# Output-projection weight staging moved into the probability buffer in attend, and the table loads and preparation of finish spread over its first slots

A Trainium2 kernel in raw Bass, reviewed for correctness before it was run.

## The reference

~~~python
import numpy as np
import jax
import jax.numpy as jnp
def _softmax(x, axis=-1):
    return jax.nn.softmax(x, axis=axis)
def _gelu(x):
    return jax.nn.gelu(x, approximate=True)
def _silu(x):
    return jax.nn.silu(x)
def _sigmoid(x):
    return jax.nn.sigmoid(x)
def _layernorm(x, axis=-1, eps=1e-05):
    m = jnp.mean(x, axis=axis, keepdims=True)
    v = jnp.var(x, axis=axis, keepdims=True)
    return (x - m) / jnp.sqrt(v + eps)
def _scatter_add(tgt, idx, src, axis=0):
    return tgt.at[idx].add(src)
def _segment_sum(src, seg, n):
    return jax.ops.segment_sum(src, seg, n)
kernel_name = 'mk_adaln_d1_jaxref_r4_faec64'
def setup_inputs(seed: int=0):
    np.random.seed(seed)
    _w = jnp.asarray
    def _L0_attn_setup():
        import jax, jax.numpy as jnp
        import numpy as np
        Q_H, KV_H, DIM = (32, 8, 1024)
        HEAD_DIM = DIM // Q_H
        FACTOR = Q_H // KV_H
        BS, SL = (2, 512)
        key = jax.random.key(seed)
        ks = jax.random.split(key, 9)
        s_in = 1.0 / np.sqrt(DIM)
        x = jax.random.normal(ks[0], (BS, SL, DIM), dtype=jnp.float32)
        wq_w = jax.random.uniform(ks[1], (DIM, Q_H * HEAD_DIM), jnp.float32, -s_in, s_in)
        wq_b = jax.random.uniform(ks[2], (Q_H * HEAD_DIM,), jnp.float32, -s_in, s_in)
        wk_w = jax.random.uniform(ks[3], (DIM, KV_H * HEAD_DIM), jnp.float32, -s_in, s_in)
        wk_b = jax.random.uniform(ks[4], (KV_H * HEAD_DIM,), jnp.float32, -s_in, s_in)
        wv_w = jax.random.uniform(ks[5], (DIM, KV_H * HEAD_DIM), jnp.float32, -s_in, s_in)
        wv_b = jax.random.uniform(ks[6], (KV_H * HEAD_DIM,), jnp.float32, -s_in, s_in)
        wo_w = jax.random.uniform(ks[7], (DIM, DIM), jnp.float32, -s_in, s_in)
        wo_b = jax.random.uniform(ks[8], (DIM,), jnp.float32, -s_in, s_in)
        return {'x': x, 'wq_w': wq_w, 'wq_b': wq_b, 'wk_w': wk_w, 'wk_b': wk_b, 'wv_w': wv_w, 'wv_b': wv_b, 'wo_w': wo_w, 'wo_b': wo_b}
    _L0_attn_in = _L0_attn_setup()
    def _L0_ffn_setup():
        import jax, jax.numpy as jnp
        import numpy as np
        LORA_SCALE = 16.0 / jnp.sqrt(16.0)
        TOP_K = 2
        key = jax.random.key(seed)
        k1, k2, k3, k4 = jax.random.split(key, 4)
        B_, S, D, O, E, R = (4, 512, 1024, 1024, 4, 16)
        x = jax.random.normal(k1, (B_, S, D), dtype=jnp.float32)
        router_w = jax.random.normal(k2, (E, D), dtype=jnp.float32) * 0.02
        A = jax.random.normal(k3, (E, R, D), dtype=jnp.float32) * 0.02
        B = jax.random.normal(k4, (O,), dtype=jnp.float32)
        B = jax.random.normal(k4, (E, O, R), dtype=jnp.float32) * 0.02
        return {'x': x, 'router_w': router_w, 'A': A, 'B': B}
    _L0_ffn_in = _L0_ffn_setup()
    _L0_c = _w((lambda *s: np.random.randn(*s).astype(np.float32) * 0.05)(4, 1024))
    _L0_wmod = _w((lambda *s: np.random.randn(*s).astype(np.float32) * 0.05)(1024, 6 * 1024) * 1024 ** (-0.5))
    _d = {'L0_attn_x': _L0_attn_in['x'], 'L0_attn_wq_w': _L0_attn_in['wq_w'], 'L0_attn_wq_b': _L0_attn_in['wq_b'], 'L0_attn_wk_w': _L0_attn_in['wk_w'], 'L0_attn_wk_b': _L0_attn_in['wk_b'], 'L0_attn_wv_w': _L0_attn_in['wv_w'], 'L0_attn_wv_b': _L0_attn_in['wv_b'], 'L0_attn_wo_w': _L0_attn_in['wo_w'], 'L0_attn_wo_b': _L0_attn_in['wo_b'], 'L0_ffn_router_w': _L0_ffn_in['router_w'], 'L0_ffn_A': _L0_ffn_in['A'], 'L0_ffn_B': _L0_ffn_in['B'], 'L0_c': _L0_c, 'L0_wmod': _L0_wmod}
    _x0 = _d['L0_attn_x']
    _d['L0_attn_x'] = jax.random.normal(jax.random.fold_in(jax.random.key(seed), 1), (4, 1024, 1024), dtype=_x0.dtype)
    del _x0
    return _d
def reference(L0_attn_x, L0_attn_wq_w, L0_attn_wq_b, L0_attn_wk_w, L0_attn_wk_b, L0_attn_wv_w, L0_attn_wv_b, L0_attn_wo_w, L0_attn_wo_b, L0_ffn_router_w, L0_ffn_A, L0_ffn_B, L0_c, L0_wmod):
    def _L0_attn_ref(x, wq_w, wq_b, wk_w, wk_b, wv_w, wv_b, wo_w, wo_b):
        import jax, jax.numpy as jnp
        import numpy as np
        Q_H, KV_H, DIM = (32, 8, 1024)
        HEAD_DIM = DIM // Q_H
        FACTOR = Q_H // KV_H
        BS, SL = (2, 512)
        bs, sl, _ = x.shape
        q = (x @ wq_w + wq_b).reshape(bs, sl, Q_H, HEAD_DIM)
        k = (x @ wk_w + wk_b).reshape(bs, sl, KV_H, HEAD_DIM)
        v = (x @ wv_w + wv_b).reshape(bs, sl, KV_H, HEAD_DIM)
        qg = q.reshape(bs, sl, KV_H, FACTOR, HEAD_DIM)
        scale = 1.0 / jnp.sqrt(jnp.asarray(HEAD_DIM, x.dtype))
        attn = jnp.einsum('bqhfd,bkhd->bhfqk', qg, k) * scale
        att = jax.nn.softmax(attn, axis=-1)
        a = jnp.einsum('bhfqk,bkhd->bqhfd', att, v)
        a = a.reshape(bs, sl, DIM)
        return a @ wo_w + wo_b
    def _L0_ffn_ref(x, router_w, A, B):
        import jax, jax.numpy as jnp
        import numpy as np
        LORA_SCALE = 16.0 / jnp.sqrt(16.0)
        TOP_K = 2
        D = x.shape[-1]
        flat = x.reshape(-1, D)
        logits = flat @ router_w.T
        topk_vals, topk_idx = jax.lax.top_k(logits, TOP_K)
        sparse = jnp.full_like(logits, -jnp.inf)
        rows = jnp.arange(logits.shape[0])[:, None]
        sparse = sparse.at[rows, topk_idx].set(topk_vals)
        gates = jax.nn.softmax(sparse, axis=-1)
        mid = jnp.einsum('tf,erf->ter', flat, A)
        all_deltas = jnp.einsum('ter,eor->teo', mid, B) * LORA_SCALE
        delta = jnp.einsum('te,teo->to', gates, all_deltas)
        return delta.reshape(*x.shape[:-1], -1)
    x = L0_attn_x
    mod = (_silu(L0_c) @ L0_wmod).reshape(L0_c.shape[0], 6, 1, -1)
    sa, ca, ga, sb, cb, gb = (mod[:, 0], mod[:, 1], mod[:, 2], mod[:, 3], mod[:, 4], mod[:, 5])
    ga = (2 * (ga >= 0) - 1) * jnp.maximum(jnp.abs(ga), 0.25)
    gb = (2 * (gb >= 0) - 1) * jnp.maximum(jnp.abs(gb), 0.25)
    h = _layernorm(x, axis=-1) * (1 + ca) + sa
    x = x + ga * _L0_attn_ref(h, L0_attn_wq_w, L0_attn_wq_b, L0_attn_wk_w, L0_attn_wk_b, L0_attn_wv_w, L0_attn_wv_b, L0_attn_wo_w, L0_attn_wo_b)
    h = _layernorm(x, axis=-1) * (1 + cb) + sb
    x = x + gb * _L0_ffn_ref(h, L0_ffn_router_w, L0_ffn_A, L0_ffn_B)
    return x
_drawn_inputs = setup_inputs
def setup_inputs(seed=0):
    import zlib
    import numpy as np
    out = dict(_drawn_inputs(seed))
    spreads = {}
    factors = {'L0_attn_wq_w': 8.0,
     'L0_attn_wq_b': 8.0,
     'L0_attn_wk_w': 8.0,
     'L0_attn_wk_b': 64.0,
     'L0_attn_wv_w': 8.0,
     'L0_attn_wv_b': 8.0,
     'L0_attn_wo_w': 8.0,
     'L0_attn_wo_b': 64.0,
     'L0_ffn_router_w': 8.0,
     'L0_ffn_A': 7.579,
     'L0_ffn_B': 7.582}
    for name, (base, spread) in spreads.items():
        noise = np.random.default_rng([zlib.crc32(name.encode()), seed]).standard_normal(out[name].shape)
        drawn = base * np.exp(spread * noise) if base else spread * noise
        out[name] = jnp.asarray(drawn.astype(out[name].dtype))
    for name, factor in factors.items():
        out[name] = (out[name] * factor).astype(out[name].dtype)
    return out
~~~

## The kernel before

This version passed the check below.

Parts that the change does not touch are left out, as marked.

~~~python
from contextlib import ExitStack
import concourse.bass as bass
from concourse import mybir
ALU = mybir.AluOpType
ACT = mybir.ActivationFunctionType
F32 = mybir.dt.float32
F32R = mybir.dt.float32r
BF16 = mybir.dt.bfloat16
AX_X = mybir.AxisListType.X
P = 128
EPS = 1e-5
GATE_FLOOR = 0.25
def is_int(i, value):
    return isinstance(i, int) and i == value
def adaln_block(nc, x, w_q, w_k, w_v, w_o, b_q, b_k, b_v, b_o, lora_in, lora_out, c_t, w_mod, ident_in, earlier_in, out):
    NTOK, D = x.shape
    NB = c_t.shape[2]
    S = NTOK // NB
    KT = D // P
    NKV = w_k.shape[1]
    HD = 32
    REP = D // NKV
    G = NKV // HD
    E = 4
    R = lora_out.shape[0] // E
    BLK = 512
    NBLK = NTOK // BLK
    KVT = NKV // P
    assert S == 2 * BLK and REP * HD == P and KT == 8 and NBLK == 8 and G == 8
    NIT = NB * G
    q_hi_d = nc.dram_tensor("q_hi_d", (NIT, P, S), F32, kind="Internal").ap()
    q_lo_d = nc.dram_tensor("q_lo_d", (NIT, P, S), F32, kind="Internal").ap()
    k_hi_d = nc.dram_tensor("k_hi_d", (NIT * HD, S), F32, kind="Internal").ap()
    k_lo_d = nc.dram_tensor("k_lo_d", (NIT * HD, S), F32, kind="Internal").ap()
    v_d = nc.dram_tensor("v_d", (NIT, P, S // P, HD), F32, kind="Internal").ap()
    att_d = nc.dram_tensor("att_d", (NIT, P, S), F32, kind="Internal").ap()
    mod_raw_d = nc.dram_tensor("mod_raw_d", (4, NB, D), F32, kind="Internal").ap()
    mod_gate_d = nc.dram_tensor("mod_gate_d", (4, NB, D), F32, kind="Internal").ap()
    with ExitStack() as whole:
        def keep(name, shape, dt):
            return whole.enter_context(nc.sbuf_tensor(name, shape, dt))
# ... lines 42 to 48 left out
def project(nc, x, w_q, w_k, w_v, b_q, b_k, b_v, c_t, w_mod, ident_in, ident,
            q_hi_d, q_lo_d, k_hi_d, k_lo_d, v_d, mod_raw_d, mod_gate_d):
    NTOK, D = x.shape
    NB = c_t.shape[2]
    KT = D // P
    NKV = w_k.shape[1]
    KVT = NKV // P
    HD = 32
    G = NKV // HD
    NW = D + 2 * NKV
    BLK = 512
    HALF = 256
    HT = HALF // P
    QG, KG, VG = KT, KVT, BLK // P
    NG = QG + KG + VG
    QK = QG + KG
    SLOTS = 4
    MOD_CHUNKS = 2 * KT
    W_CHUNKS = 2 * KT
    OBANKS = 4
    NBLK = NTOK // BLK
    PREPARE = {-1: [("fetch", 0)], 0: [("stats", 0)], 1: [("norm", 0)], 2: [("turn", 0, 0), ("turn", 0, 1)],
# ... lines 71 to 74 left out
    MODULATE = {-1: [("rows", 0)], 3: [("mod", 0), ("rows", 1)], 11: [("mod", 1)]}
    FIRST = [ev for hf in range(2) for ev in
# ... lines 77 to 93 left out
    with ExitStack() as ctx:
        def sb(name, shape, dt):
            return ctx.enter_context(nc.sbuf_tensor(name, shape, dt))
        def sem(name):
            return ctx.enter_context(nc.semaphore(name))
# ... lines 99 to 126 left out
        t_ps = ctx.enter_context(nc.psum_tensor("t_ps", [P, 2, 512], F32))
        o_ps = ctx.enter_context(nc.psum_tensor("o_ps", [P, OBANKS, 512], F32))
        m_ps = ctx.enter_context(nc.psum_tensor("m_ps", [P, 512], F32))
# ... lines 130 to 158 left out
        with nc.Block() as block:
            @block.sync
            def _(sp):
# ... lines 162 to 165 left out
                sp.dma_start(cs[:, :, :], c_t).then_inc(small_in, 16)
                sp.dma_start(ident[:, :], ident_in).then_inc(small_in, 16)
                sp.dma_start(bias_qk[:, 0:QG], b_q).then_inc(small_in, 16)
                sp.dma_start(bias_qk[:, QG:QK], b_k).then_inc(small_in, 16)
                sp.dma_start(bias_v[:, :], b_v.partition_broadcast(P)).then_inc(small_in, 16)
                fetch(0)
                for ch in range(MOD_CHUNKS):
# ... lines 173 to 234 left out
            @block.scalar
            def _(act):
                act.wait_ge(small_in, 80)
                nc.scalar.activation(ce[:, :, :], cs[:, :, :], ACT.Exp, scale=-1.0).then_inc(c_exp, 1)
                count = [0] * SLOTS
                def weights():
                    for ch in range(W_CHUNKS):
                        slot, kt = ch % SLOTS, ch // 2
                        count[slot] += 16 if ch % 2 == 0 else 32
                        act.wait_ge(stage_in[slot], 16 * MOD_CHUNKS // SLOTS + count[slot])
                        cols = slice(0, D) if ch % 2 == 0 else slice(D, NW)
                        nc.scalar.copy(w_hi[:, kt, cols], stage[:, slot, 0:cols.stop - cols.start])\
                          .then_inc(w_hi_done, 1)
                def do(i, b, par, evs, vec):
                    for ev in evs:
                        if ev[0] == "stats":
                            half = i * 2 + (2 + ev[1])
                            act.wait_ge(stats_done, half + 1)
                            nc.scalar.activation(std[:, :], mv[:, :, 1], ACT.Sqrt, bias=eps[:, 0:1])\
                              .then_inc(std_done, 1)
                        elif ev[0] == "turn":
                            hf, kt = ev[1:]
                            tile = i * (2 * KT) + ((2 + hf) * KT + kt)
                            if kt == 0 and hf == 0 and not is_int(i, -1):
                                act.wait_ge(o_ready, i * NG)
                            act.wait_ge(h_ready, tile + 1)
                            nc.scalar.copy(h_hi[:, 1 - par, kt, hf * HALF:(hf + 1) * HALF], h_f[:, kt % 2, :])\
                              .then_inc(h_hi_done, 1)
                        elif ev[0] == "group" and ev[1] < QK:
                            g = ev[1]
                            act.wait_ge(o_taken, i * NG + (g + 1))
                            act.wait_ge(qk_out[g % 2], i * (32 * QK // 2) + 32 * (g // 2))
                            nc.scalar.copy(o_hi[:, g % 2, :], o_f[:, g % 2, :]).then_inc(o_hi_done, 1)
                do(-1, -1, 1, FIRST, None)
                weights()
                blocks(act, do)
            @block.gpsimd
            def _(pool):
                def weights():
                    for ch in range(W_CHUNKS):
                        slot, kt = ch % SLOTS, ch // 2
                        cols = slice(0, D) if ch % 2 == 0 else slice(D, NW)
                        pool.wait_ge(w_hi_done, ch + 1)
                        nc.gpsimd.tensor_tensor(w_lo[:, kt, cols], stage[:, slot, 0:cols.stop - cols.start],
                                                w_hi[:, kt, cols].bitcast(F32), ALU.subtract).then_inc(w_lo_done, 1)
                def do(i, b, par, evs, vec):
                    for ev in evs:
                        if ev[0] == "turn":
                            hf, kt = ev[1:]
                            tile = i * (2 * KT) + ((2 + hf) * KT + kt)
                            cols = slice(hf * HALF, (hf + 1) * HALF)
                            pool.wait_ge(h_hi_done, tile + 1)
                            nc.gpsimd.tensor_tensor(h_lo[:, 1 - par, kt, cols], h_f[:, kt % 2, :],
                                                    h_hi[:, 1 - par, kt, cols].bitcast(F32), ALU.subtract)\
                              .then_inc(h_lo_done, 1)
                        elif ev[0] == "group" and ev[1] < QK:
                            g = ev[1]
                            pool.wait_ge(o_hi_done, i * QK + (g + 1))
                            nc.gpsimd.tensor_tensor(o_lo[:, g % 2, :], o_f[:, g % 2, :],
                                                    o_hi[:, g % 2, :].bitcast(F32), ALU.subtract)\
# ... lines 295 to 299 left out
            def _(dve):
                nc.vector.memset(eps[:, :], EPS)
                dve.wait_ge(c_exp, 1)
                nc.vector.tensor_scalar(cr[:, :, :], ce[:, :, :], 1.0, None, ALU.add).then_inc(c_step, 1)
                dve.wait_ge(c_step, 1)
                nc.vector.reciprocal(ce[:, :, :], cr[:, :, :]).then_inc(c_step, 1)
                dve.wait_ge(c_step, 2)
                nc.vector.tensor_tensor(cr[:, :, :], cs[:, :, :], ce[:, :, :], ALU.mult).then_inc(c_step, 1)
                dve.wait_ge(c_step, 3)
                nc.vector.tensor_copy(c_rep[:, :, :].rearrange("p k (b r) -> p k b r", b=NB),
                                      cr[:, :, :].unsqueeze(3).broadcast_to([P, KT, NB, 8])).then_inc(c_done, 1)
                def do(i, b, par, evs, vec):
                    for ev in evs:
# ... lines 313 to 333 left out
                        elif ev[0] == "turn":
# ... lines 335 to 347 left out
                            nc.vector.tensor_scalar(h_f[:, kt % 2, :], t_ps[:, kt % 2, 0:HALF],
                                                    scale1[:, kt, bass.ds(at, 1)], shift[:, kt, bass.ds(at, 1)],
                                                    ALU.mult, ALU.add).then_inc(h_ready, 1)
                        elif ev[0] == "group":
                            g = ev[1]
                            dve.wait_ge(o_ready, i * NG + (g + 1))
                            bank = (par * NG + g) % OBANKS
                            if g < QK:
                                if not (is_int(i, 0) and g < 2):
                                    dve.wait_ge(o_lo_done, i * QK + (g - 1))
                                nc.vector.tensor_scalar(o_f[:, g % 2, :], o_ps[:, bank, :], bias_qk[:, g:g + 1],
                                                        None, ALU.add).then_inc(o_taken, 1)
                            else:
                                v = g - QK
                                dve.wait_ge(v_out[v % 2], i * (16 * VG // 2) + 16 * (v // 2))
                                nc.vector.tensor_tensor(v_f[:, v % 2, :], o_ps[:, bank, 0:NKV], bias_v[:, :],
                                                        ALU.add).then_inc(o_taken, 1)
                        elif ev == ("mod", 1):
                            dve.wait_ge(stage_used, vec * (2 * SLOTS) + (MOD_CHUNKS + 2 * SLOTS))
# ... lines 367 to 376 left out
                            dve.wait_ge(row_step, vec * 3 + 3)
                            nc.vector.tensor_tensor(mgate[:, :], mmax[:, :], mmin[:, :], ALU.add).then_inc(row_ready, 1)
                do(-1, -1, 1, FIRST, None)
                blocks(dve, do)
            @block.tensor
            def _(pe):
# ... lines 383 to 390 left out
                def do(i, b, par, evs, vec):
                    for ev in evs:
# ... lines 393 to 422 left out
                        elif ev[0] == "mod":
# ... lines 424 to 426 left out
                            for s in range(SLOTS):
                                pe.wait_ge(stage_in[s], vec * 32 + (stage_base[s] + 16 * (part + 1)))
                                for j in range(4):
                                    last = nc.tensor.matmul(m_ps[32 * j:32 * j + 32, 0:HALF],
# ... lines 431 to 440 left out
def attend(nc, w_o, ident, wo_hi, wo_lo, q_hi_d, q_lo_d, k_hi_d, k_lo_d, v_d, att_d):
    NIT, _, S = q_hi_d.shape
    HD = 32
    REP = P // HD
    KT = w_o.shape[0] // P
    D = w_o.shape[1]
    SCALE = float(HD) ** -0.5
    QW = 512
    NQW = S // QW
    HEADS = REP // NQW
    NPAIR = NIT * REP // HEADS
    NKT = S // P
    STEPS = NKT
    TILES = STEPS * REP
    STACK = 3 * HD
    ROWS = STACK + 3
    QR = 4
    SUMMED = 6
    SUMS = SUMMED - 1
    RAWS = NKT - SUMMED
    LATE_DEN = 3
    DIVIDE = 4
    PIECES = 4
    LATE = 3
    ring = []
    for jj in range(HEADS):
        for t in range(NKT):
            if t == LATE:
                ring.append(("m", jj - 1))
            ring.append(("s", jj, t))
    NRING = len(ring)
    NS = HEADS * NKT
    assert NRING % 2 == 0
    AHEAD = 8
# ... lines 475 to 492 left out
    with ExitStack() as ctx:
        def sb(name, shape, dt):
            return ctx.enter_context(nc.sbuf_tensor(name, shape, dt))
        def ps(name, shape):
            return ctx.enter_context(nc.psum_tensor(name, shape, F32))
        def sem(name):
            return ctx.enter_context(nc.semaphore(name))
# ... lines 500 to 508 left out
        rest2 = sb("rest2", [P, NKT], F32)
        m_parts = sb("m_parts", [P, HEADS, NKT, P], BF16)
        num_sb = sb("num_sb", [P, QW], F32)
        den_t = sb("den_t", [P, QW // 32, 32], F32)
        rden_c = sb("rden_c", [P, QW // 32], F32)
        rden = sb("rden", [P, QW], F32)
        a_sb = sb("a_sb", [P, 2, QW], F32)
        wo_st = sb("wo_st", [P, D], F32)
        st_ps = ps("st_ps", [P, 2, QW])
        s_ps = ps("s_ps", [P, 2, S])
        num_ps = ps("num_ps", [P, QW])
        den_ps = ps("den_ps", [P, QW])
        q_in = [sem(f"q_in{u}") for u in range(QR)]
        k_in = [sem(f"k_in{u}") for u in range(2)]
        v_in = [sem(f"v_in{u}") for u in range(2)]
        wo_in = sem("wo_in")
        wo_hi_done = sem("wo_hi_done")
        wo_lo_done = sem("wo_lo_done")
        consts = sem("consts")
        s_ready = sem("s_ready")
        max_done = sem("max_done")
        m_step = sem("m_step")
# ... lines 531 to 557 left out
        with nc.Block() as block:
            @block.sync
            def _(sp):
# ... lines 561 to 572 left out
                def store(pair, slot):
                    par = slot % 2
                    sp.wait_ge(a_ready, pair + 1)
                    for h in range(NQW):
                        sp.dma_start(att_d.rearrange("i p s -> (i p) s")[bass.ds(pair * (HEADS * HD), HEADS * HD),
                                                                         h * QW:(h + 1) * QW],
                                     a_sb[h * HEADS * HD:(h + 1) * HEADS * HD, par, :]).then_inc(a_out[par], 16)
                load_k(0, 0)
                load_q(0, 0)
                load_q(1, 1)
                load_v(0, 0)
                load_q(2, 2)
                def do(pair, slot, it):
                    u = slot // 2
                    if not below(pair, 1):
                        sp.wait_ge(st_ready, pair * TILES)
                    if slot % 2 == 0 and not is_int(it, NIT - 1):
                        load_k(it + 1, 1 - u)
                    if below(pair, NPAIR - QR + 1) or not isinstance(pair, int):
# ... lines 592 to 600 left out
                for u in range(2):
                    sp.wait_ge(a_out[u], 16 * NQW * NPAIR // 2)
            @block.gpsimd
            def _(pool):
                nc.gpsimd.memset(ones[:, :], 1.0)
                nc.gpsimd.memset(m_parts[:, :, :, :], 0.0)
                nc.gpsimd.tensor_copy(ident_b[:, :], ident[:, :]).then_inc(consts, 1)
                def split(n):
                    if not is_int(n, 0):
                        pool.wait_ge(wo_lo_done, n)
                    pool.dma_start(wo_st[:, :], w_o[bass.ds(n * P, P), :]).then_inc(wo_in, 16)
                    pool.wait_ge(wo_in, n * 16 + 16)
                    hi = wo_hi[:, bass.ds(n, 1), :].rearrange("p k n -> p (k n)")
                    lo = wo_lo[:, bass.ds(n, 1), :].rearrange("p k n -> p (k n)")
                    nc.gpsimd.tensor_copy(hi, wo_st[:, :]).then_inc(wo_hi_done, 1)
                    pool.wait_ge(wo_hi_done, n + 1)
                    nc.gpsimd.tensor_tensor(lo, wo_st[:, :], hi.bitcast(F32), ALU.subtract).then_inc(wo_lo_done, 1)
                split(0)
                with pool.Fori(1, KT) as n:
                    split(n)
                def do(pair, slot, it):
                    total = p_sum[:, slot % 2, :, :]
                    for kt in range(1, SUMMED):
                        pool.wait_ge(exp_done, pair * TILES + (kt * REP + REP))
                        if kt == 1:
                            if not below(pair, 2):
                                pool.wait_ge(sum_used, pair - 1)
                            before = p_t[:, 0, :, :]
                        else:
                            pool.wait_ge(sum_done, pair * SUMS + (kt - 1))
                            before = total
                        nc.gpsimd.tensor_tensor(total, before, p_t[:, kt, :, :], ALU.add).then_inc(sum_done, 1)
                pairs(pool, do)
            @block.scalar
            def _(act):
                def put(pair, slot, e):
# ... lines 637 to 639 left out
                    if jj < 0:
                        pair, slot, jj = pair - 1, (slot - 1) % QR, HEADS - 1
                    if not below(pair, QR):
                        act.wait_ge(st_ready, (pair - (QR - 1)) * TILES)
                    act.wait_ge(m_ready, pair * HEADS + (jj + 1))
                    nc.scalar.copy(q_st[STACK:ROWS, slot, jj, :], s_ps[STACK:ROWS, e % 2, :]).then_inc(m_put, 1)
                start(put)
                def take_num(pair):
                    act.wait_ge(num_done, pair * STEPS + STEPS)
                    if not below(pair, 1):
                        act.wait_ge(a_ready, pair)
                    nc.scalar.copy(num_sb[:, :], num_ps[:, :]).then_inc(num_taken, 1)
                def do(pair, slot, it):
                    for s in range(STEPS):
                        if s == 1 and not below(pair, 1):
                            take_num(pair - 1)
                        if not below(pair, 1):
                            act.wait_ge(num_done, (pair - 1) * STEPS + (s + 1))
                            if s < SUMMED:
                                act.wait_ge(sum_done, (pair - 1) * SUMS + max(s, 1))
                            else:
                                act.wait_ge(den_done, (pair - 1) * RAWS + (s - SUMMED + 1))
                        for c in range(REP):
                            act.wait_ge(st_ready, pair * TILES + (s * REP + c + 1))
                            nc.scalar.activation(p_t[:, s, c, :], st_ps[:, c % 2, :], ACT.Exp, scale=SCALE)\
                              .then_inc(exp_done, 1)
                            if c == 1:
                                ahead, e = PLAN[s][0]
                                put(pair + ahead, (slot + ahead) % QR, e)
# ... lines 669 to 671 left out
            def _(dve):
                nc.vector.memset(k_st[STACK:ROWS, :, :].bitcast(F32), 1.0).then_inc(consts, 1)
                dve.wait_ge(consts, 2)
                def entry(pair, slot, e):
# ... lines 676 to 688 left out
                    base = pair * (4 * HEADS) + 4 * jj
                    nc.vector.tensor_scalar(part[0], mx[:, jj, :], -1.0, None, ALU.mult).then_inc(m_step, 1)
                    dve.wait_ge(m_step, base + 1)
                    nc.vector.scalar_tensor_tensor(rest1[:, :], mx[:, jj, :], -1.0, part[0], ALU.mult,
                                                   ALU.subtract).then_inc(m_step, 1)
                    dve.wait_ge(m_step, base + 2)
                    nc.vector.tensor_copy(part[1], rest1[:, :]).then_inc(m_step, 1)
                    dve.wait_ge(m_step, base + 3)
                    nc.vector.tensor_tensor(rest2[:, :], rest1[:, :], part[1], ALU.subtract).then_inc(m_step, 1)
                    dve.wait_ge(m_step, base + 4)
                    nc.vector.tensor_copy(part[2], rest2[:, :]).then_inc(m_made, 1)
                start(entry)
                def divide(pair, par, piece):
# ... lines 702 to 819 left out
def finish(nc, x, b_o, lora_in, lora_out, earlier_in, ident, wo_hi, wo_lo, att_d, mod_raw_d, mod_gate_d, out):
    NTOK, D = x.shape
    KT = D // P
    NB = mod_raw_d.shape[1]
    G = att_d.shape[0] // NB
    E = 4
    ER = lora_out.shape[0]
    R = ER // E
    LORA_SCALE = 4.0
    NT = NTOK // P
    TPB = NT // NB
    HW = 512
    XR = 8
    with ExitStack() as ctx:
        def sb(name, shape, dt):
            return ctx.enter_context(nc.sbuf_tensor(name, shape, dt))
        def ps(name, shape):
            return ctx.enter_context(nc.psum_tensor(name, shape, F32))
        def sem(name):
            return ctx.enter_context(nc.semaphore(name))
# ... lines 840 to 872 left out
        gmid = sb("gmid", [P, ER], F32)
        gmid_t = sb("gmid_t", [ER, 2, P], F32)
        o_ps = ps("o2_ps", [P, 2, D])
        t_ps = ps("t2_ps", [P, D])
        g_ps = ps("g_ps", [P, 512])
        d_ps = ps("d_ps", [P, HW])
        MID_T = slice(P, 2 * P)
        tables_in = sem("tables_in")
        consts = sem("consts2")
        prep = sem("prep")
        mod_turned = sem("mod_turned")
        a_in = [sem(f"a_in{u}") for u in range(2)]
        x_in = [sem(f"x_in{u}") for u in range(4)]
        a_hi_done = sem("a_hi_done")
        a_lo_done = sem("a_lo_done")
        o_ready = sem("o2_ready")
# ... lines 889 to 901 left out
        gmid_ready = sem("gmid_ready")
        gmid_turned = sem("gmid_turned")
        gmid_taken = sem("gmid_taken")
        d_ready = sem("d_ready")
        y_ready = sem("y_ready")
        y_out = [sem(f"y_out{u}") for u in range(XR)]
        TABLES = 16 * (6 + 2 * NB)
        def slots(eng, do):
            for t in range(TPB):
                do(t, 0, t)
            with eng.Fori(1, NB) as b:
                for t in range(TPB):
                    do(b * TPB + t, b, t)
            for t in range(LAG):
                do(NT + t, NB, t)
        LAG = 4
# ... lines 918 to 921 left out
        def batch(table, b):
            return table[:, bass.ds(b, 1), :].rearrange("p b n -> p (b n)")
        with nc.Block() as block:
            @block.sync
            def _(sp):
                for u in range(XR):
                    sp.sem_inc(y_out[u], 16)
                sp.dma_start(bo_f[:, :], b_o).then_inc(tables_in, 16)
                sp.dma_start(down[:, :, :], lora_in).then_inc(tables_in, 16)
                for b in range(NB):
                    sp.dma_start(ga[:, b, :], mod_gate_d[0, b, :].partition_broadcast(P)).then_inc(tables_in, 16)
                sp.dma_start(earlier[:, :, :], earlier_in).then_inc(tables_in, 16)
                sp.dma_start(up_w[:, :], lora_out).then_inc(tables_in, 16)
                for b in range(NB):
                    sp.dma_start(up[:, b, :], mod_gate_d[3, b, :].partition_broadcast(ER)).then_inc(tables_in, 16)
                for v in range(2):
                    sp.dma_start(mod_rows[:, v, :], mod_raw_d[1 + v].rearrange("b (k p) -> (b k) p", p=P))\
                      .then_inc(tables_in, 16)
                def do(slot, b, t):
                    now = tile_of(slot, b, t, 0)
                    if now:
                        T, b, t = now
                        u = t % 2
                        if not (is_int(T, 0) or is_int(T, 1)):
                            sp.wait_ge(a_lo_done, T - 1)
                        src = att_d.rearrange("i p s -> (i p) s")[bass.ds(b * (G * P), G * P), t * P:(t + 1) * P]
                        sp.dma_start(a_f[:, u, :, :], src.rearrange("(k p) s -> p k s", p=P)).then_inc(a_in[u], 16)
                        if not (isinstance(T, int) and T < 4):
                            sp.wait_ge(x1_ready, T - 3)
                        sp.dma_start(x_sb[:, t % 4, :], x[bass.ds(T * P, P), :]).then_inc(x_in[t % 4], 16)
                def both(slot, b, t):
                    do(slot, b, t)
                    old = tile_of(slot, b, t, LAG)
                    if old:
                        T, _, t = old
                        sp.wait_ge(y_ready, T * 2 + 2)
                        sp.dma_start(out[bass.ds(T * P, P), :], x1[:, t % XR, :]).then_inc(y_out[t % XR], 16)
                slots(sp, both)
                for u in range(XR):
                    sp.wait_ge(y_out[u], 16 * NT // XR + 16)
            @block.gpsimd
            def _(pool):
                def do(slot, b, t):
                    now = tile_of(slot, b, t, 0)
                    if now:
                        T, b, t = now
                        u = t % 2
                        pool.wait_ge(a_hi_done, T + 1)
                        nc.gpsimd.tensor_tensor(a_lo[:, u, :, :], a_f[:, u, :, :], a_hi[:, u, :, :].bitcast(F32),
                                                ALU.subtract).then_inc(a_lo_done, 1)
                slots(pool, do)
            @block.scalar
            def _(act):
                def do(slot, b, t):
                    now = tile_of(slot, b, t, 0)
                    if now:
                        T, _, tt = now
                        u = tt % 2
                        act.wait_ge(a_in[u], (T - u) * 8 + 16)
                        if not (is_int(T, 0) or is_int(T, 1)):
                            act.wait_ge(o_ready, T * 2 - 2)
                        nc.scalar.copy(a_hi[:, u, :, :], a_f[:, u, :, :]).then_inc(a_hi_done, 1)
                    now = tile_of(slot, b, t, 2)
                    if now:
                        act.wait_ge(var_done, now[0] + 1)
                        nc.scalar.activation(std[:, :], mv[:, 1:2], ACT.Sqrt, bias=eps[:, 0:1]).then_inc(std_done, 1)
                    now = tile_of(slot, b, t, 3)
                    if now:
                        act.wait_ge(low_ready, now[0] + 1)
                        nc.scalar.activation(ex[:, :], low[:, :], ACT.Exp).then_inc(ex_done, 1)
                    now = tile_of(slot, b, t, 2)
                    if now:
                        T, bb, tt = now
                        act.wait_ge(prep, 3)
                        act.wait_ge(turned, T + 1)
                        for kt in range(KT):
                            last = nc.scalar.activation(h_t[:, tt % 2, kt, :], t_ps[:, kt * P:(kt + 1) * P],
                                                        ACT.Identity, bias=batch(shift2, bb)[:, kt:kt + 1],
                                                        scale=batch(scale2, bb)[:, kt:kt + 1])
                        last.then_inc(h_ready, 1)
                    now = tile_of(slot, b, t, 3)
                    if now:
                        T, _, tt = now
                        act.wait_ge(gmid_turned, T + 1)
                        nc.scalar.copy(gmid_t[:, tt % 2, :], g_ps[0:ER, MID_T]).then_inc(gmid_taken, 1)
                act.wait_ge(consts, 1)
                act.wait_ge(prep, 3)
                slots(act, do)
            @block.vector
            def _(dve):
                nc.vector.memset(eps[:, :], EPS)
                nc.vector.memset(ones[:, :].bitcast(F32), 1.0)
                nc.vector.memset(bo[:, :].bitcast(F32), 0.0).then_inc(consts, 1)
                dve.wait_ge(consts, 1)
                dve.wait_ge(tables_in, TABLES)
                nc.vector.tensor_copy(bo[0:1, :], bo_f[:, :])
                nc.vector.scalar_tensor_tensor(up[:, :, :], up[:, :, :], LORA_SCALE,
                                               up_w[:, :].unsqueeze(1).broadcast_to([ER, NB, D]), ALU.mult, ALU.mult)
                dve.wait_ge(mod_turned, 1)
                nc.vector.tensor_copy(shift2[:, :, :].rearrange("p b k -> p (b k)"), t_ps[:, 0:NB * KT])
                nc.vector.tensor_scalar(scale2[:, :, :].rearrange("p b k -> p (b k)"), t_ps[:, P:P + NB * KT],
                                        1.0, None, ALU.add).then_inc(prep, 1)
                dve.wait_ge(prep, 1)
                nc.vector.tensor_tensor(bo[32:33, :], bo_f[:, :], bo[0:1, :].bitcast(F32), ALU.subtract)\
                  .then_inc(prep, 2)
                def do(slot, b, t):
                    now = tile_of(slot, b, t, 2)
                    if now:
                        T, bb, tt = now
                        xs = x1[:, tt % XR, :]
                        if not (isinstance(T, int) and T < XR):
                            dve.wait_ge(y_out[tt % XR], (T - tt) * (16 // XR) + 16)
                        dve.wait_ge(o_ready, T * 2 + 2)
                        nc.vector.tensor_tensor(xs, o_ps[:, tt % 2, :], batch(ga, bb), ALU.mult).then_inc(ln_step, 1)
                        dve.wait_ge(ln_step, T * 3 + 1)
                        dve.wait_ge(x_in[tt % 4], (T - tt % 4) * 4 + 16)
                        nc.vector.tensor_tensor(xs, xs, x_sb[:, tt % 4, :], ALU.add).then_inc(x1_ready, 1)
                        dve.wait_ge(x1_ready, T + 1)
                        for c in range(2):
# ... lines 1041 to 1050 left out
                        nc.vector.tensor_scalar(xn[:, :], xs, mv[:, 0:1], rstd[:, :], ALU.subtract, ALU.mult)\
                          .then_inc(xn_ready, 1)
                    mids = tile_of(slot, b, t, 3)
                    if mids:
                        T = mids[0]
                        at = [0]
                        def step(ins):
                            at[0] += 1
                            ins.then_inc(r_step, 1)
                            dve.wait_ge(r_step, T * STEPS + at[0])
                        STEPS = 9
                        dve.wait_ge(mid_ready, T + 1)
                        step(nc.vector.tensor_copy(mid[:, :], g_ps[:, 0:ER + E]))
# ... lines 1064 to 1068 left out
                        step(nc.vector.tensor_reduce(top[:, :], logit, AX_X, ALU.max))
                        nc.vector.tensor_scalar(low[:, :], logit, top[:, 0:1], None, ALU.subtract).then_inc(low_ready, 1)
                        step(nc.vector.tensor_tensor(tied[:, :, :], tied[:, :, :], earlier[:, :, :], ALU.mult))
                        step(nc.vector.tensor_tensor(above[:, :, :], above[:, :, :], tied[:, :, :], ALU.add))
# ... lines 1073 to 1089 left out
                    if now:
                        add(now, 1)
                def add(now, half):
                    T, _, tt = now
                    cols = slice(half * HW, (half + 1) * HW)
                    dve.wait_ge(d_ready, T * 2 + (half + 1))
                    nc.vector.tensor_tensor(x1[:, tt % XR, cols], d_ps[:, :], x1[:, tt % XR, cols], ALU.add)\
                      .then_inc(y_ready, 1)
                slots(dve, do)
            @block.tensor
            def _(pe):
                pe.wait_ge(tables_in, TABLES)
                for v in range(2):
                    last = nc.tensor.transpose(t_ps[:, v * P:v * P + NB * KT], mod_rows[:, v, :],
                                               ident[0:NB * KT, 0:NB * KT])
                last.then_inc(mod_turned, 1)
                pe.wait_ge(prep, 3)
                def project_half(now, half):
                    T, _, tt = now
                    cols = slice(half * HW, (half + 1) * HW)
                    u = tt % 2
                    if half == 0:
                        pe.wait_ge(a_lo_done, T + 1)
# ... lines 1113 to 1127 left out
                    nc.tensor.matmul(d_ps[:, :], gmid_t[:, tt % 2, :], batch(up, bb)[:, half * HW:(half + 1) * HW],
                                     start=True, stop=True).then_inc(d_ready, 1)
                def do(slot, b, t):
                    proj, turn, mids, add = (tile_of(slot, b, t, lag) for lag in (1, 2, 3, 4))
                    if proj:
                        project_half(proj, 0)
                    if mids:
                        T, _, tt = mids
                        pe.wait_ge(h_ready, T + 1)
                        if not is_int(T, 0):
                            pe.wait_ge(gmid_taken, T)
                        for k in range(KT):
                            last = nc.tensor.matmul(g_ps[:, 0:P], h_t[:, tt % 2, k, :], down[:, k, :],
                                                    start=k == 0, stop=k == KT - 1)
                        last.then_inc(mid_ready, 1)
                    if add:
                        experts_half(add, 0)
                    if proj:
                        project_half(proj, 1)
                    if turn:
                        T = turn[0]
                        pe.wait_ge(xn_ready, T + 1)
                        if not is_int(T, 0):
                            pe.wait_ge(h_ready, T)
                        for k in range(KT):
                            last = nc.tensor.transpose(t_ps[:, k * P:(k + 1) * P], xn[:, k * P:(k + 1) * P], ident[:, :])
                        last.then_inc(turned, 1)
                    if mids:
                        T = mids[0]
                        pe.wait_ge(prep, 3)
                        pe.wait_ge(gmid_ready, T + 1)
                        nc.tensor.transpose(g_ps[0:ER, MID_T], gmid[:, :], ident[:, :]).then_inc(gmid_turned, 1)
                    if add:
                        experts_half(add, 1)
                slots(pe, do)
def kernel(L0_attn_x, L0_attn_wq_w, L0_attn_wq_b, L0_attn_wk_w, L0_attn_wk_b, L0_attn_wv_w, L0_attn_wv_b,
# ... lines 1164 to 1192 left out
    args = {n: nc.dram_tensor(n, a.shape, mybir.dt.from_np(a.dtype), kind="ExternalInput").ap()
            for n, a in arrays.items()}
    out = nc.dram_tensor("out", (bsz * s, d), F32, kind="ExternalOutput").ap()
# ... lines 1196 to 1199 left out
~~~

## The change

In `attend`, the dedicated staging tile `wo_st` and the per-chunk load loop on the GpSimd queue go away. Two SP loads place all of `w_o` in `p_t`, which is idle before the first exponentials; ScalarE makes the high part and GpSimd the low part. In `finish`, the single `tables_in`/`prep` gate becomes separate semaphores, so the first projection no longer waits for every table. The LoRA up-weights are scaled on GpSimd while the first tiles are in flight.

~~~diff
--- before.py
+++ after.py
@@ -460,8 +460,9 @@
     RAWS = NKT - SUMMED
     LATE_DEN = 3
     DIVIDE = 4
     PIECES = 4
+    assert KT == NKT
     LATE = 3
     ring = []
     for jj in range(HEADS):
         for t in range(NKT):
@@ -512,17 +513,16 @@
         den_t = sb("den_t", [P, QW // 32, 32], F32)
         rden_c = sb("rden_c", [P, QW // 32], F32)
         rden = sb("rden", [P, QW], F32)
         a_sb = sb("a_sb", [P, 2, QW], F32)
-        wo_st = sb("wo_st", [P, D], F32)
         st_ps = ps("st_ps", [P, 2, QW])
         s_ps = ps("s_ps", [P, 2, S])
         num_ps = ps("num_ps", [P, QW])
         den_ps = ps("den_ps", [P, QW])
         q_in = [sem(f"q_in{u}") for u in range(QR)]
         k_in = [sem(f"k_in{u}") for u in range(2)]
         v_in = [sem(f"v_in{u}") for u in range(2)]
-        wo_in = sem("wo_in")
+        wo_in = [sem(f"wo_in{k}") for k in range(2)]
         wo_hi_done = sem("wo_hi_done")
         wo_lo_done = sem("wo_lo_done")
         consts = sem("consts")
         s_ready = sem("s_ready")
@@ -579,8 +579,12 @@
                                      a_sb[h * HEADS * HD:(h + 1) * HEADS * HD, par, :]).then_inc(a_out[par], 16)
                 load_k(0, 0)
                 load_q(0, 0)
                 load_q(1, 1)
+                for part in range(2):
+                    ks = slice(part * KT // 2, (part + 1) * KT // 2)
+                    sp.dma_start(p_t[:, ks, 0:D // QW, :],
+                                 w_o.rearrange("(k p) (j n) -> p k j n", p=P, n=QW)[:, ks]).then_inc(wo_in[part], 16)
                 load_v(0, 0)
                 load_q(2, 2)
                 def do(pair, slot, it):
                     u = slot // 2
@@ -604,21 +608,12 @@
             def _(pool):
                 nc.gpsimd.memset(ones[:, :], 1.0)
                 nc.gpsimd.memset(m_parts[:, :, :, :], 0.0)
                 nc.gpsimd.tensor_copy(ident_b[:, :], ident[:, :]).then_inc(consts, 1)
-                def split(n):
-                    if not is_int(n, 0):
-                        pool.wait_ge(wo_lo_done, n)
-                    pool.dma_start(wo_st[:, :], w_o[bass.ds(n * P, P), :]).then_inc(wo_in, 16)
-                    pool.wait_ge(wo_in, n * 16 + 16)
-                    hi = wo_hi[:, bass.ds(n, 1), :].rearrange("p k n -> p (k n)")
-                    lo = wo_lo[:, bass.ds(n, 1), :].rearrange("p k n -> p (k n)")
-                    nc.gpsimd.tensor_copy(hi, wo_st[:, :]).then_inc(wo_hi_done, 1)
-                    pool.wait_ge(wo_hi_done, n + 1)
-                    nc.gpsimd.tensor_tensor(lo, wo_st[:, :], hi.bitcast(F32), ALU.subtract).then_inc(wo_lo_done, 1)
-                split(0)
-                with pool.Fori(1, KT) as n:
-                    split(n)
+                for k in range(KT):
+                    pool.wait_ge(wo_hi_done, k + 1)
+                    nc.gpsimd.tensor_tensor(wo_lo[:, k, :], p_t[:, k, 0:D // QW, :].rearrange("p j n -> p (j n)"),
+                                            wo_hi[:, k, :].bitcast(F32), ALU.subtract).then_inc(wo_lo_done, 1)
                 def do(pair, slot, it):
                     total = p_sum[:, slot % 2, :, :]
                     for kt in range(1, SUMMED):
                         pool.wait_ge(exp_done, pair * TILES + (kt * REP + REP))
@@ -642,8 +637,12 @@
                     if not below(pair, QR):
                         act.wait_ge(st_ready, (pair - (QR - 1)) * TILES)
                     act.wait_ge(m_ready, pair * HEADS + (jj + 1))
                     nc.scalar.copy(q_st[STACK:ROWS, slot, jj, :], s_ps[STACK:ROWS, e % 2, :]).then_inc(m_put, 1)
+                for k in range(KT):
+                    act.wait_ge(wo_in[k // (KT // 2)], 16)
+                    nc.scalar.copy(wo_hi[:, k, :], p_t[:, k, 0:D // QW, :].rearrange("p j n -> p (j n)"))\
+                      .then_inc(wo_hi_done, 1)
                 start(put)
                 def take_num(pair):
                     act.wait_ge(num_done, pair * STEPS + STEPS)
                     if not below(pair, 1):
@@ -658,8 +657,10 @@
                             if s < SUMMED:
                                 act.wait_ge(sum_done, (pair - 1) * SUMS + max(s, 1))
                             else:
                                 act.wait_ge(den_done, (pair - 1) * RAWS + (s - SUMMED + 1))
+                        else:
+                            act.wait_ge(wo_lo_done, s + 1)
                         for c in range(REP):
                             act.wait_ge(st_ready, pair * TILES + (s * REP + c + 1))
                             nc.scalar.activation(p_t[:, s, c, :], st_ps[:, c % 2, :], ACT.Exp, scale=SCALE)\
                               .then_inc(exp_done, 1)
@@ -876,11 +877,17 @@
         t_ps = ps("t2_ps", [P, D])
         g_ps = ps("g_ps", [P, 512])
         d_ps = ps("d_ps", [P, HW])
         MID_T = slice(P, 2 * P)
-        tables_in = sem("tables_in")
+        bo_in = sem("bo_in")
+        mod_in = sem("mod_in")
+        ga_in = sem("ga_in")
+        lora_loaded = sem("lora_loaded")
+        LORA_LOADS = 16 * (3 + NB)
+        bo_ready = sem("bo_ready")
+        mod_ready = sem("mod_ready")
+        up_step = sem("up_step")
         consts = sem("consts2")
-        prep = sem("prep")
         mod_turned = sem("mod_turned")
         a_in = [sem(f"a_in{u}") for u in range(2)]
         x_in = [sem(f"x_in{u}") for u in range(4)]
         a_hi_done = sem("a_hi_done")
@@ -904,9 +911,8 @@
         gmid_taken = sem("gmid_taken")
         d_ready = sem("d_ready")
         y_ready = sem("y_ready")
         y_out = [sem(f"y_out{u}") for u in range(XR)]
-        TABLES = 16 * (6 + 2 * NB)
         def slots(eng, do):
             for t in range(TPB):
                 do(t, 0, t)
             with eng.Fori(1, NB) as b:
@@ -925,19 +931,23 @@
             @block.sync
             def _(sp):
                 for u in range(XR):
                     sp.sem_inc(y_out[u], 16)
-                sp.dma_start(bo_f[:, :], b_o).then_inc(tables_in, 16)
-                sp.dma_start(down[:, :, :], lora_in).then_inc(tables_in, 16)
-                for b in range(NB):
-                    sp.dma_start(ga[:, b, :], mod_gate_d[0, b, :].partition_broadcast(P)).then_inc(tables_in, 16)
-                sp.dma_start(earlier[:, :, :], earlier_in).then_inc(tables_in, 16)
-                sp.dma_start(up_w[:, :], lora_out).then_inc(tables_in, 16)
-                for b in range(NB):
-                    sp.dma_start(up[:, b, :], mod_gate_d[3, b, :].partition_broadcast(ER)).then_inc(tables_in, 16)
-                for v in range(2):
-                    sp.dma_start(mod_rows[:, v, :], mod_raw_d[1 + v].rearrange("b (k p) -> (b k) p", p=P))\
-                      .then_inc(tables_in, 16)
+                sp.dma_start(bo_f[:, :], b_o).then_inc(bo_in, 16)
+                def tables(slot):
+                    if slot == 0:
+                        for v in range(2):
+                            sp.dma_start(mod_rows[:, v, :], mod_raw_d[1 + v].rearrange("b (k p) -> (b k) p", p=P))\
+                              .then_inc(mod_in, 16)
+                        for b in range(NB):
+                            sp.dma_start(ga[:, b, :], mod_gate_d[0, b, :].partition_broadcast(P)).then_inc(ga_in, 16)
+                    if slot == 1:
+                        sp.dma_start(down[:, :, :], lora_in).then_inc(lora_loaded, 16)
+                        sp.dma_start(earlier[:, :, :], earlier_in).then_inc(lora_loaded, 16)
+                        sp.dma_start(up_w[:, :], lora_out).then_inc(lora_loaded, 16)
+                        for b in range(NB):
+                            sp.dma_start(up[:, b, :], mod_gate_d[3, b, :].partition_broadcast(ER))\
+                              .then_inc(lora_loaded, 16)
                 def do(slot, b, t):
                     now = tile_of(slot, b, t, 0)
                     if now:
                         T, b, t = now
@@ -950,8 +960,10 @@
                             sp.wait_ge(x1_ready, T - 3)
                         sp.dma_start(x_sb[:, t % 4, :], x[bass.ds(T * P, P), :]).then_inc(x_in[t % 4], 16)
                 def both(slot, b, t):
                     do(slot, b, t)
+                    if isinstance(slot, int):
+                        tables(slot)
                     old = tile_of(slot, b, t, LAG)
                     if old:
                         T, _, t = old
                         sp.wait_ge(y_ready, T * 2 + 2)
@@ -968,8 +980,16 @@
                         u = t % 2
                         pool.wait_ge(a_hi_done, T + 1)
                         nc.gpsimd.tensor_tensor(a_lo[:, u, :, :], a_f[:, u, :, :], a_hi[:, u, :, :].bitcast(F32),
                                                 ALU.subtract).then_inc(a_lo_done, 1)
+                    if is_int(slot, 1):
+                        pool.wait_ge(lora_loaded, LORA_LOADS)
+                        for bb in range(NB):
+                            nc.gpsimd.tensor_tensor(up[:, bb, :], up[:, bb, :], up_w[:, :], ALU.mult)\
+                              .then_inc(up_step, 1)
+                        pool.wait_ge(up_step, NB)
+                        nc.gpsimd.tensor_scalar(up[:, :, :], up[:, :, :], LORA_SCALE, None, ALU.mult)\
+                          .then_inc(up_step, 1)
                 slots(pool, do)
             @block.scalar
             def _(act):
                 def do(slot, b, t):
@@ -991,9 +1011,9 @@
                         nc.scalar.activation(ex[:, :], low[:, :], ACT.Exp).then_inc(ex_done, 1)
                     now = tile_of(slot, b, t, 2)
                     if now:
                         T, bb, tt = now
-                        act.wait_ge(prep, 3)
+                        act.wait_ge(mod_ready, 1)
                         act.wait_ge(turned, T + 1)
                         for kt in range(KT):
                             last = nc.scalar.activation(h_t[:, tt % 2, kt, :], t_ps[:, kt * P:(kt + 1) * P],
                                                         ACT.Identity, bias=batch(shift2, bb)[:, kt:kt + 1],
@@ -1004,27 +1024,25 @@
                         T, _, tt = now
                         act.wait_ge(gmid_turned, T + 1)
                         nc.scalar.copy(gmid_t[:, tt % 2, :], g_ps[0:ER, MID_T]).then_inc(gmid_taken, 1)
                 act.wait_ge(consts, 1)
-                act.wait_ge(prep, 3)
                 slots(act, do)
             @block.vector
             def _(dve):
                 nc.vector.memset(eps[:, :], EPS)
                 nc.vector.memset(ones[:, :].bitcast(F32), 1.0)
                 nc.vector.memset(bo[:, :].bitcast(F32), 0.0).then_inc(consts, 1)
                 dve.wait_ge(consts, 1)
-                dve.wait_ge(tables_in, TABLES)
-                nc.vector.tensor_copy(bo[0:1, :], bo_f[:, :])
-                nc.vector.scalar_tensor_tensor(up[:, :, :], up[:, :, :], LORA_SCALE,
-                                               up_w[:, :].unsqueeze(1).broadcast_to([ER, NB, D]), ALU.mult, ALU.mult)
+                dve.wait_ge(bo_in, 16)
+                nc.vector.tensor_copy(bo[0:1, :], bo_f[:, :]).then_inc(bo_ready, 1)
+                dve.wait_ge(bo_ready, 1)
+                nc.vector.tensor_tensor(bo[32:33, :], bo_f[:, :], bo[0:1, :].bitcast(F32), ALU.subtract)\
+                  .then_inc(bo_ready, 1)
                 dve.wait_ge(mod_turned, 1)
                 nc.vector.tensor_copy(shift2[:, :, :].rearrange("p b k -> p (b k)"), t_ps[:, 0:NB * KT])
                 nc.vector.tensor_scalar(scale2[:, :, :].rearrange("p b k -> p (b k)"), t_ps[:, P:P + NB * KT],
-                                        1.0, None, ALU.add).then_inc(prep, 1)
-                dve.wait_ge(prep, 1)
-                nc.vector.tensor_tensor(bo[32:33, :], bo_f[:, :], bo[0:1, :].bitcast(F32), ALU.subtract)\
-                  .then_inc(prep, 2)
+                                        1.0, None, ALU.add).then_inc(mod_ready, 1)
+                dve.wait_ge(ga_in, 16 * NB)
                 def do(slot, b, t):
                     now = tile_of(slot, b, t, 2)
                     if now:
                         T, bb, tt = now
@@ -1053,8 +1071,10 @@
                     mids = tile_of(slot, b, t, 3)
                     if mids:
                         T = mids[0]
                         at = [0]
+                        if is_int(T, 0):
+                            dve.wait_ge(lora_loaded, LORA_LOADS)
                         def step(ins):
                             at[0] += 1
                             ins.then_inc(r_step, 1)
                             dve.wait_ge(r_step, T * STEPS + at[0])
@@ -1097,14 +1117,9 @@
                       .then_inc(y_ready, 1)
                 slots(dve, do)
             @block.tensor
             def _(pe):
-                pe.wait_ge(tables_in, TABLES)
-                for v in range(2):
-                    last = nc.tensor.transpose(t_ps[:, v * P:v * P + NB * KT], mod_rows[:, v, :],
-                                               ident[0:NB * KT, 0:NB * KT])
-                last.then_inc(mod_turned, 1)
-                pe.wait_ge(prep, 3)
+                pe.wait_ge(bo_ready, 2)
                 def project_half(now, half):
                     T, _, tt = now
                     cols = slice(half * HW, (half + 1) * HW)
                     u = tt % 2
@@ -1130,10 +1145,19 @@
                 def do(slot, b, t):
                     proj, turn, mids, add = (tile_of(slot, b, t, lag) for lag in (1, 2, 3, 4))
                     if proj:
                         project_half(proj, 0)
+                        if is_int(proj[0], 0):
+                            pe.wait_ge(mod_in, 32)
+                            for v in range(2):
+                                last = nc.tensor.transpose(t_ps[:, v * P:v * P + NB * KT], mod_rows[:, v, :],
+                                                           ident[0:NB * KT, 0:NB * KT])
+                            last.then_inc(mod_turned, 1)
                     if mids:
                         T, _, tt = mids
+                        if is_int(T, 0):
+                            pe.wait_ge(lora_loaded, LORA_LOADS)
+                            pe.wait_ge(up_step, NB + 1)
                         pe.wait_ge(h_ready, T + 1)
                         if not is_int(T, 0):
                             pe.wait_ge(gmid_taken, T)
                         for k in range(KT):
@@ -1145,17 +1169,19 @@
                     if proj:
                         project_half(proj, 1)
                     if turn:
                         T = turn[0]
+                        if is_int(T, 0):
+                            pe.wait_ge(mod_ready, 1)
                         pe.wait_ge(xn_ready, T + 1)
                         if not is_int(T, 0):
                             pe.wait_ge(h_ready, T)
                         for k in range(KT):
                             last = nc.tensor.transpose(t_ps[:, k * P:(k + 1) * P], xn[:, k * P:(k + 1) * P], ident[:, :])
                         last.then_inc(turned, 1)
                     if mids:
                         T = mids[0]
-                        pe.wait_ge(prep, 3)
+                        pe.wait_ge(mod_ready, 1)
                         pe.wait_ge(gmid_ready, T + 1)
                         nc.tensor.transpose(g_ps[0:ER, MID_T], gmid[:, :], ident[:, :]).then_inc(gmid_turned, 1)
                     if add:
                         experts_half(add, 1)
~~~

## The check

The check is the build for the chip, then a run in the instruction-level simulator with its race detector on. The run must end, and the outputs must be finite and agree with the reference within bounds. The ways it can end:

A. it passes
B. a data race: two accesses to the same memory (SBUF, PSUM or DRAM) that nothing orders, a PSUM bank conflict among them
C. a semaphore race: a wait that different increments can meet, or an increment or clear that is not ordered with a wait and can change what the wait sees
D. deadlock or hang: instructions wait on each other for ever, whether the build finds the cycle, the simulator stops, or the run times out
E. NaN or inf turns up in an output or on the way
F. wrong values: finite, but they differ from the reference by more than the check allows
G. a read of memory that was never written or still holds another tile's data, or an access out of bounds
H. the build refuses the kernel: no space, an operand or instruction that the hardware rules do not allow, or a check of the builder such as low-precision accumulation
I. the chip stops the program with an error

## The review, before the run

**`p_t` as staging (attend).**
- The two SP loads write `p_t[:, ks, 0:D // QW, :]` with `ks` 0:4 and 4:8, shape [128, 4, 2, 512]. The rearranged `w_o` slice has the same shape.
- Each load has its own semaphore. `act.wait_ge(wo_in[k // (KT // 2)], 16)` asks for the full count of the one load that holds chunk `k`.
- Only columns 0:2 of the REP axis are read back, and those are the ones written. They are contiguous, so `"p j n -> p (j n)"` merges.

**First overwrite of `p_t`.**
- Exp of pair 0, step `s`, writes `p_t[:, s, c, :]` after `act.wait_ge(wo_lo_done, s + 1)`.
- Pool's subtraction `k` follows `wo_hi_done >= k + 1`. So count `s + 1` means that load, ScalarE copy and subtraction of chunk `s` have all finished.
- The highest wait is 8 and Pool makes exactly 8 increments; `assert KT == NKT` ties the two together.
- The wait sits in the `else` of `below(pair, 1)`, so pair 0 must be unrolled with an integer. It must be already, since otherwise `take_num(pair - 1)` would run for pair −1.
- PE and the Pool sums touch `p_t` only after `exp_done`.

**Progress in attend.** SP issues the `w_o` loads after `load_q(1, 1)` without a new wait. ScalarE does all eight copies before `start(put)`, and Pool does its eight subtractions before `pairs`. Neither needs anything from the pair loop, so there is no cycle.

**dtype of `p_t`: the least certain place.** Its declaration is not shown. The Trainium skill's page "DMA: Bandwidth & Descriptors" allows a cast only on the GpSimd queue and counts any float32r destination as a cast. A bf16 or float32r `p_t` would therefore be refused on `sp.dma_start`. The visible code points to F32. Pool adds `p_t` without the `.bitcast(F32)` that F32R tiles get elsewhere, and `ones` is memset without one. `w_o`'s 1024 values fill two of four 512-wide slots.

**Load counts in finish.**
- `mod_in`: 2 loads, wait 32.
- `ga_in`: 4 loads, wait 64.
- `lora_loaded`: `down`, `earlier`, `up_w` and 4 × `up` make 7 loads, wait 112.
- All of these are full totals, so a partial mix cannot satisfy them. `tables` runs only for integer slots 0 and 1.

**Readers in finish.**
- `bo` and `ones` reach PE through `bo_ready >= 2`, whose second increment follows the memsets and the copy on VectorE.
- `ga` is guarded on VectorE by `ga_in`, `mod_rows` on PE by `mod_in`, and `earlier` on VectorE by `lora_loaded` at tile 0.
- `down` and `up` are guarded on PE at slot 3, before `experts_half` at slot 4.
- `up` is updated in place: four products, `pool.wait_ge(up_step, NB)`, then the scale. PE waits for 5. Multiplying by 4.0 last changes no rounding.

**`t_ps`.** The modulation transposes now run after `project_half(proj, 0)` at slot 1. VectorE reads them after `mod_turned`. The next writer is the turn at slot 2, held by `pe.wait_ge(mod_ready, 1)`. Between the two PE writes only `o_ps` is written, in other banks. ScalarE reads `shift2`/`scale2` after `mod_ready`.

**Deadlock walk in finish.**
1. ScalarE slot 0 needs only `consts` and `a_in`, and Pool slot 0 follows it.
2. PE slot 1 needs `a_lo_done` 1 and `mod_in`, both available.
3. VectorE then passes `mod_turned` and `ga_in`, and PE finishes `o_ready` 2.
4. Pool slot 1 makes `a_lo` of tile 1 before waiting for `lora_loaded`, which SP issues in slot 1 without a blocking wait.
5. PE slot 2 gets `a_lo_done` 2. At slot 3 it needs `up_step` 5, which Pool finished before its slot 2.

**Space and names.** SBUF shrinks by 4 KiB per partition. Seven semaphores replace two in finish, and attend gains one. A leftover use of `prep`, or a duplicate name, in hidden lines is a small risk.

Chances: A 86, B 4, C 1, D 2, E 1, F 1, G 1, H 4, I 0.

Forecast: A.

## The result

The version passed the check.

## Why

The run ended clean with the race detector on. No earlier try and no run with a part left out is shown, so the reasons below come from the code. The slips named are not run.

**Loading into `p_t`.** Each half of `w_o` has its own semaphore. `act.wait_ge(wo_in[k // (KT // 2)], 16)` asks for the full count of the load that holds chunk `k`. With one shared semaphore and a wait of 16 for the first half, increments from both loads in flight could have met the wait early.

**Reusing `p_t`.** Pool's subtraction is the last reader of chunk `k`, and it follows ScalarE's copy through `pool.wait_ge(wo_hi_done, k + 1)`. Pair 0's exponentials of step `s` write the same chunk after `act.wait_ge(wo_lo_done, s + 1)`. Pool makes eight increments and the last wait is 8. With `s` in place of `s + 1`, the exponentials could overwrite chunk `s` while Pool still reads it.

**The split.** The high part now comes from `nc.scalar.copy` and no longer from GpSimd. The low part is computed from the stored high part, `wo_hi[:, k, :].bitcast(F32)`, so it takes up whatever rounding the engine made in the high part. `project` already splits its weights this way.

**Order inside `finish`.** In code order VectorE makes both `bo_ready` increments first and only then reaches `dve.wait_ge(mod_turned, 1)`. PE waits for `pe.wait_ge(bo_ready, 2)`, runs the first half-projection, and only then issues the transposes that raise `mod_turned`. The old code made row 32 of `bo` after the `mod_turned` wait. Had that order been kept, VectorE would have waited for PE's transposes while PE waited for `bo_ready` to reach 2: a deadlock.

**`t_ps`.** The modulation transposes are at slot 1 and the first turn is at slot 2. The turn waits for `mod_ready`, which VectorE raises with the second of its two reads of `t_ps`. PE also waits there for `xn_ready` of tile 0, which VectorE raises later in its own order, so `mod_ready` states directly an order that would otherwise rest on VectorE's queue.

**`up`.** Seven loads give 112, and `LORA_LOADS = 16 * (3 + NB)` is 112. Pool makes four products, waits for `up_step` 4, scales, and raises it to 5. PE waits for `NB + 1`, which is 5. A wait of `NB` would not cover the scaling; the order would then rest on PE's wait for `a_lo_done` of tile 2 at slot 3, which Pool raises after the scaling in its own order. The factor 4.0 is a power of two, so applying it last changes no rounding outside overflow and underflow.

**Progress of the loads.** SP issues the slot 1 tables after `do(1)`, which holds no wait for tile 1. Pool's wait for `lora_loaded` comes after it has issued `a_lo` of tile 1.

The evidence does not settle how much time the change saves or how near the outputs lie to the bounds. The declaration of `p_t` is among the lines left out; the pass shows that the build accepts the SP loads into it.

## On a chip

No chip run is shown. The Trainium skill's page "ScalarE: Activation LUTs" says the Exp and Sqrt tables are not exact in fp32; the numerical margin on silicon is not shown. The skill's page "SBUF — State Buffer" says a VectorE instruction with two SBUF inputs contends with GpSimd reads, so how well the work moved to Pool overlaps also needs a measurement.

## The review in hindsight

The forecast was right. The deciding step was "count `s + 1` means that load, ScalarE copy and subtraction of chunk `s` have all finished", which follows the reused bytes to their last reader on another engine. The load totals and the `up_step` count of 5 were worked out with numbers.

Two steps were thinner. The deadlock walk says "PE slot 1 needs `a_lo_done` 1 and `mod_in`, both available" and leaves out the `pe.wait_ge(bo_ready, 2)` that PE meets first. The walk is sound only because VectorE raises `bo_ready` twice before it waits for `mod_turned`. The diff shows this, and it is where the old order would have closed a cycle.

The review also did not say why moving the high part of `w_o` from GpSimd to ScalarE keeps the values right. The answer is in the subtraction, which reads the stored `wo_hi`.

Its doubt about the dtype of `p_t` was fair, since the declaration is left out; the pass shows the build accepted the loads.

## What to carry to other kernels

When an idle buffer becomes staging space, find the last reader of each piece on every engine. Check that the first overwrite waits for that reader's count, off-by-one included.

When one start-up gate is split into several semaphores and a producer moves later, walk each engine in code order again: everything the moved producer needs must be raised before the waits that depend on it.

Loads in flight on one semaphore can meet a partial count together. Wait for the full total, or give each separately awaited load its own semaphore.
